# A change to a kernel

A Trainium2 kernel in raw Bass. Each change is traced through the code before it is run; then its result is given, and at the end why.

## The inputs

From the reference program:

~~~python
kernel_name = 'mk_gnn_ffn_d1_gnn_r32_958f5f'
~~~

The reference program's inputs, by name, type and shape:

~~~text
x: float32 [3125, 256]
src: int32 [50000]
dst: int32 [50000]
edge_attr_5: float32 [50000, 5]
node_type_19: int32 [3125]
L0_gnn_Wk: float32 [19, 256, 192]
L0_gnn_bk: float32 [19, 192]
L0_gnn_Wq: float32 [19, 256, 192]
L0_gnn_bq: float32 [19, 192]
L0_gnn_Wv: float32 [19, 256, 192]
L0_gnn_bv: float32 [19, 192]
L0_gnn_Wa: float32 [19, 512, 256]
L0_gnn_ba: float32 [19, 256]
L0_gnn_gamma: float32 [19, 256]
L0_gnn_beta: float32 [19, 256]
L0_gnn_w_time: float32 [32]
L0_gnn_b_time: float32 [32]
L0_ffn_gate_w: float32 [256, 16]
L0_ffn_gate_b: float32 [16]
L0_ffn_w1: float32 [16, 256, 512]
L0_ffn_b1: float32 [16, 512]
L0_ffn_w2: float32 [16, 512, 256]
L0_ffn_b2: float32 [16, 256]
L0_ffn_gamma: float32 [256]
L0_ffn_beta: float32 [256]
~~~

## The kernel

This version passes the check below. Parts that the changes do not touch are left out, as marked.

~~~python
from contextlib import ExitStack
import concourse.bass as bass
from concourse import mybir
P = 128
F32 = mybir.dt.float32
BF16 = mybir.dt.bfloat16
I32 = mybir.dt.int32
ALU = mybir.AluOpType
ACT = mybir.ActivationFunctionType
AX_X = mybir.AxisListType.X
RMAX = bass.bass_isa.ReduceOp.max
NODES = 3125
EDGES = 50000
TILES = -(-NODES // P)
TYPES = 19
IN = 256
KC = IN // P
PROJ = 192
TD = 32
HEADS = 4
DK = 56
HD = HEADS * DK
HEAD_SCALE = 1.0 / 56.0 ** 0.5
EPS = 1e-5
WCOLS = 2 * PROJ + DK
ROW = 2 * HD
# ... lines 27 to 29 left out
EC = 400
HG = 20
C = 4
BLOCKS = 2 * TILES
WIN = 8
WCOL = WIN * C
GMAX = -(-(2 * EDGES // C + BLOCKS + 4 * WIN) // 16) * 16
UNITS = EC // 4
PAD_SLOT = 1.3e7
ROUND = 1.5 * 2.0 ** 23
# ... lines 40 to 46 stand in the diff
EW = KC * FF + FC * IN + FC
class Chain:
    def __init__(self, eng, sem):
        self.eng, self.sem, self.base, self.n = eng, sem, 0, 0
# ... lines 51 to 58 stand in the diff
    def at(self, base):
        self.base, self.n = base, 0
def build(nc, cst, ids, attr, x, types, Wk, Wv, Wq, bk, bv, bq, Wa, ba, gb, wt, bt,
          gate_w, gate_b, ew, b2, fgb, out):
    with ExitStack() as ctx:
        def sb(name, shape, dt=F32):
# ... lines 65 to 76 stand in the diff
        fills_i = sb("fills_i", [P, 4], I32)
# ... lines 78 to 91 stand in the diff
            def __init__(self, at=0):
                self.at = at
            def take(self, *shape, dt=F32):
                n = 1
                for s in shape:
                    n *= s
                words = n if dt != BF16 else (n + 1) // 2
                v = arena[:, self.at:self.at + words]
                self.at += words
                assert self.at <= ARENA, self.at
                if dt != F32:
                    v = v.bitcast(dt)
                if len(shape) == 2:
                    v = v.rearrange("p (a b) -> p a b", a=shape[0])
                elif len(shape) == 3:
                    v = v.rearrange("p (a b c) -> p a b c", a=shape[0], b=shape[1])
                elif len(shape) == 4:
                    v = v.rearrange("p (a b c d) -> p a b c d", a=shape[0], b=shape[1], c=shape[2])
                return v
        bank = [ctx.enter_context(nc.psum_tensor(f"bank{i}", [P, 512], F32)) for i in range(8)]
        s1 = Arena()
        ids_i = s1.take(2, EC, dt=I32)
        tmp_i = s1.take(2, EC, dt=I32)
        idf = s1.take(2, EC)
# ... lines 116 to 122 stand in the diff
        identb = s1.take(P, dt=BF16)
        lohs = s1.take(2, 4, 2, dt=BF16)
        oht = s1.take(2, 4, P)
        junk = s1.take(4, P)
        ohhf = s1.take(4, TILES)
        selp = s1.take(4, 2, TILES)
        selv = s1.take(4, 2)
        rank = s1.take(4)
        rtot = s1.take(4)
        rank_i = s1.take(4, dt=I32)
        quad_i = s1.take(4, dt=I32)
        quad = s1.take(4)
# ... lines 135 to 141 stand in the diff
        maxdeg = s1.take(TILES)
        chunks_i = s1.take(TILES, dt=I32)
        chunks = s1.take(TILES)
        startf = s1.take(BLOCKS + 1)
        fillf = s1.take(4)
        at_hist = s1.at
# ... lines 148 to 156 left out
        bq_rest = s2.take(PROJ - DK)
        xt = s2.take(KC, P)
        xtile = s2.take(2, IN)
        oh_type = s2.take(P)
        kvt = s2.take(ROW)
# ... lines 162 to 184 stand in the diff
        at_b = s4.at
        w_low = s4.take(TYPES, IN)
        xm4 = arena[:, at_b:at_b + TYPES * IN].rearrange("p (t k n) -> p t k n", t=TYPES, k=KC)
        b_out = s4.take(IN)
# ... lines 189 to 213 left out
        gb16 = s5.take(EXPERTS)
        b2_sb = s5.take(IN)
        gt_sb = s5.take(P)
        gstat = s5.take(EXPERTS)
# ... lines 218 to 230 stand in the diff
        def chunk_range(eng, b):
            lo = eng.value_load(start_i[0:1, bass.ds(b, 1)], min_val=0, max_val=GMAX - 64)
            hi = eng.value_load(start_i[0:1, bass.ds(b + 1, 1)], min_val=1, max_val=GMAX - 48)
            return lo, hi
        def chunk_total(eng):
            return eng.value_load(start_i[0:1, BLOCKS:BLOCKS + 1], min_val=BLOCKS, max_val=GMAX - 48)
        def flat(ap):
            return ap.rearrange("p o n -> p (o n)")
        @block.sync
        def _(sp):
            sp.dma_start(con[:, :], cst).then_inc(S["s_con"], 16)
# ... lines 242 to 245 left out
            for k in range(2):
                sp.dma_start(kv[0:1, HD * k:HD * k + HD], zero[0:1, 0:HD]).then_inc(S["s_kvz"], 16)
            for l in range(2):
                sp.wait_ge(S["s_start"], l + 1)
                lo = sp.value_load(fills_i[0:1, 2 * l:2 * l + 1], min_val=0, max_val=GMAX // 16 - 1)
                hi = sp.value_load(fills_i[0:1, 2 * l + 1:2 * l + 2], min_val=1, max_val=GMAX // 16)
                with sp.Fori(lo, hi, 1) as i:
                    sp.dma_start(ell_fill[bass.ds(i, 1), :, :].rearrange("o p w -> (o p) w"),
                                 zero[:, :]).then_inc(S["s_fill"], 16)
            sp.wait_ge(S["s_slot"], 2 * UNITS)
            sp.wait_ge(s_sc[0], 64 * UNITS)
            sp.wait_ge(s_sc[1], 64 * UNITS)
            for k in range(KC):
                sp.dma_start(w_kvq[:, k, :, 0:PROJ], Wk[:, k, :, :]).then_inc(S["s_w"], 16)
                sp.dma_start(w_kvq[:, k, :, PROJ:2 * PROJ], Wv[:, k, :, :]).then_inc(S["s_w"], 16)
                sp.dma_start(w_kvq[:, k, :, 2 * PROJ:WCOLS], Wq[:, k, :, 0:DK]).then_inc(S["s_w"], 16)
                sp.dma_start(q_rest[:, k, :, :], Wq[:, k, :, DK:PROJ]).then_inc(S["s_w"], 16)
            sp.dma_start(b_kvq[0:TYPES, 0:PROJ], bk).then_inc(S["s_w"], 16)
            sp.dma_start(b_kvq[0:TYPES, PROJ:2 * PROJ], bv).then_inc(S["s_w"], 16)
            sp.dma_start(b_kvq[0:TYPES, 2 * PROJ:WCOLS], bq[:, 0:DK]).then_inc(S["s_w"], 16)
            sp.dma_start(bq_rest[0:TYPES, :], bq[:, DK:PROJ]).then_inc(S["s_w"], 16)
            sp.dma_start(typrow_i, types.to_broadcast([P, TILES * P])).then_inc(S["s_typ"], 16)
            with sp.Fori(0, TILES, 1) as t:
                row = sp.snap(t * P + 1)
                sp.wait_ge(S["s_kout"], 3 * t + 3)
                sp.dma_start(kv[bass.ds(row, P), :], kvt).then_inc(S["s_kvw"], 16)
            sp.wait_ge(S["s_kvw"], 16 * TILES)
            total = chunk_total(sp)
            sp.dma_start(wtb[:, 0, :], wt.to_broadcast([P, TD])).then_inc(S["s_wt"], 16)
            sp.dma_start(wtb[:, 1, :], bt.to_broadcast([P, TD])).then_inc(S["s_wt"], 16)
# ... lines 276 to 297 stand in the diff
                    sp.wait_ge(S["s_w4m"], 1)
                sp.dma_start(w_low, Wa[:, KC + k, :, :]).then_inc(s_w4[k], 16)
            sp.dma_start(b_out[0:TYPES, :], ba).then_inc(S["s_gb"], 16)
            sp.dma_start(gb_sb[0:TYPES, :], gb).then_inc(S["s_gb"], 16)
            sp.dma_start(typrow4_i, types.to_broadcast([P, TILES * P])).then_inc(S["s_typ4"], 16)
# ... lines 303 to 308 left out
            sp.dma_start(fgb_sb, fgb.to_broadcast([P, 2 * IN])).then_inc(S["s_w5"], 16)
# ... lines 310 to 323 left out
        def _(pool):
            pool.memset(dummy[:, :], 0.0).then_inc(S["s_hold"], 1)
            def hold(n):
                pool.wait_ge(S["s_hold"], n)
                pool.tensor_tensor(dummy[:, 0:1], dummy[:, 1:2], dummy[:, 2:3], ALU.add).then_inc(S["s_hold"], 1)
            for l in range(2):
# ... lines 330 to 332 left out
                hi = pool.value_load(fills_i[0:1, 2 * l + 1:2 * l + 2], min_val=1, max_val=GMAX // 16)
                pool.wait_ge(S["s_fill"], 16 * hi)
                hold(1 + l * (UNITS + 1))
                with pool.Fori(0, UNITS // 2, 1) as i:
                    for b in range(2):
                        pool.wait_ge(S["s_slot"], 2 * i + b + 1 + l * UNITS)
                        hold(2 * i + b + 2 + l * (UNITS + 1))
                        for c in range(4):
                            pool.indirect_dma_start(
                                out=ell, out_offset=bass.IndirectOffsetOnAxis(ap=slot[:, b, c:c + 1], axis=0),
                                in_=stage[:, b, c, :], in_offset=None, bounds_check=GMAX * C * P - 1,
                                oob_is_err=False).then_inc(s_sc[b], 16)
            total = chunk_total(pool)
# ... lines 346 to 371 stand in the diff
            act.wait_ge(S["s_attr"], 16)
            for l in range(2):
                for k, src in enumerate((0, 1 + l, 2 - l)):
                    act.activation(pay[:, l, :, 1 + k:2 + k], attr_sb[:, :, src:src + 1], ACT.Ln, bias=1.0)\
# ... lines 376 to 386 left out
            def typed_in(t, first=False):
# ... lines 388 to 390 left out
                act.copy(xt, bank[2][:, 0:IN].rearrange("p (k n) -> p k n", k=KC)).then_inc(S["s_xt"], 1)
            def kv_out(t, first=False):
                act.wait_ge(S["s_kmm"], TYPES * (t + 1))
                if not first:
                    act.wait_ge(S["s_kvw"], 16 * t)
                act.copy(kvt[:, 0:PROJ], bank[3][:, 0:PROJ]).then_inc(S["s_kout"], 1)
                act.copy(kvt[:, HD:HD + PROJ], bank[3][:, PROJ:2 * PROJ]).then_inc(S["s_kout"], 1)
                act.copy(flat(qs[:, bass.ds(t, 1), :]), bank[3][:, 2 * PROJ:WCOLS]).then_inc(S["s_kout"], 1)
            typed_in(0, True)
            typed_in(1)
            kv_out(0, True)
            with act.Fori(1, TILES - 1, 1) as t:
# ... lines 403 to 429 stand in the diff
                    act.wait_ge(S["s_m4"], TYPES * t)
                act.copy(xt4, bank[2][:, 0:IN].rearrange("p (k n) -> p k n", k=KC)).then_inc(S["s_xt4"], 1)
            typed_in4(0, True)
            with act.Fori(1, TILES, 1) as t:
# ... lines 434 to 437 left out
            def turned5(t, b):
                act.wait_ge(S["s_tp5"], t + 1)
                src = bank[b][:, 0:IN].rearrange("p (k n) -> p k n", k=KC)
                act.copy(tt5[:, b, :, :], src)
                act.copy(xn2t[:, :, bass.ds(t * P, P)], src).then_inc(S["s_t5"], 1)
# ... lines 443 to 447 left out
            act.activation(top[:, 3, :], top[:, 2, :], ACT.Exp).then_inc(S["s_e5d"], 1)
            with act.Fori(0, TILES, 1) as t:
                act.wait_ge(S["s_gtp"], t + 1)
                act.copy(gt_sb[0:EXPERTS, :], bank[2][0:EXPERTS, 0:P]).then_inc(S["s_gt"], 1)
            def relu(e, b, gi, first=False):
                it = (2 * e + b) * NG + gi
                hb = (b * NG + gi) % 2
                for f in range(FC):
                    for hh in range(2):
# ... lines 457 to 459 left out
                        act.activation(ht[:, hb, f, hh * HALF:(hh + 1) * HALF], bank[2 * (f % 2) + hh][:, 0:HALF],
                                       ACT.Relu, bias=wexp[:, b, EW - FC + f:EW - FC + f + 1]).then_inc(S["s_relu"], 1)
# ... lines 462 to 471 left out
        def _(pe):
            def counts(n, b, l, first=False):
# ... lines 474 to 476 left out
                for c in range(HG):
                    last = pe.matmul(bank[b][:, c * TILES:(c + 1) * TILES], ohl[:, b, c, :],
                                     ohh[:, b, c, 0:TILES], start=True, stop=True)
                last.then_inc(S["s_hps"], 1)
            def places(i, b, l):
# ... lines 482 to 486 left out
                for c in range(4):
                    pe.matmul(bank[4 + b][:, c * P:(c + 1) * P], lohs[:, b, c, 0:1].to_broadcast([P, P]),
                              identb, start=True, stop=False)
                    last = pe.matmul(bank[4 + b][:, c * P:(c + 1) * P], lohs[:, b, c, 1:2].to_broadcast([P, P]),
                                     identb, start=False, stop=True)
                last.then_inc(S["s_copy"], 1)
                pe.wait_ge(S["s_oht"], n)
                for c in range(4):
                    pe.matmul(bank[6 + b][:, (2 * c) * TILES:(2 * c + 1) * TILES], oht[:, b, c, :],
                              flat(excl[:, bass.ds((2 * i + b) * 4 + c, 1), :]), start=True, stop=True)
                    last = pe.matmul(bank[6 + b][:, (2 * c + 1) * TILES:(2 * c + 2) * TILES], oht[:, b, c, :],
                                     base, start=True, stop=True)
                last.then_inc(S["s_pg"], 1)
# ... lines 500 to 508 left out
            def turn(t, b, first=False):
# ... lines 510 to 512 left out
                for k in range(KC):
                    last = pe.transpose(bank[2][:, k * P:(k + 1) * P], xtile[:, b, k * P:(k + 1) * P], ident)
                last.then_inc(S["s_tp"], 1)
            def typed(t, first=False):
                pe.wait_ge(S["s_ohty"], t + 1)
# ... lines 518 to 520 left out
                for y in range(TYPES):
                    pe.wait_ge(S["s_mask"], TYPES * t + y + 1)
                    for k in range(KC):
                        last = pe.matmul(bank[3][:, 0:WCOLS], xm[:, y, k, :], w_kvq[:, k, y, :], start=False,
                                         stop=(y == TYPES - 1 and k == KC - 1))
                    last.then_inc(S["s_kmm"], 1)
# ... lines 527 to 529 left out
            with pe.Fori(0, (TILES - 3) // 2, 1) as i:
                for b in range(2):
                    turn(2 * i + b + 2, b)
                    typed(2 * i + b + 1)
# ... lines 534 to 551 stand in the diff
                    pe.wait_ge(S["s_xt4"], t)
                for k in range(KC):
                    last = pe.transpose(bank[2][:, k * P:(k + 1) * P], xtile4[:, b, k * P:(k + 1) * P], ident)
                last.then_inc(S["s_tp4"], 1)
            def typed4(t, first=False):
# ... lines 557 to 560 left out
                for y in range(TYPES):
                    pe.wait_ge(S["s_m4"], TYPES * t + y + 1)
                    for k in range(KC):
                        last = pe.matmul(bank[3][:, 0:IN], xm4[:, y, k, :], w_out[:, k, y, :], start=False,
                                         stop=(y == TYPES - 1 and k == KC - 1))
                    last.then_inc(S["s_mm4"], 1)
# ... lines 567 to 581 left out
            def turn5(t, b):
                pe.wait_ge(S["s_x5"], t + 1)
                for k in range(KC):
                    last = pe.transpose(bank[b][:, k * P:(k + 1) * P], xt5[:, b, k * P:(k + 1) * P], ident)
                last.then_inc(S["s_tp5"], 1)
# ... lines 587 to 605 left out
            def hidden(e, b, gi, first=False):
# ... lines 607 to 609 left out
                for f in range(FC):
                    for hh in range(2):
                        if not first or f > 1:
                            pe.wait_ge(S["s_relu"], it * FC * 2 + f * 2 + hh - 3)
                        for k in range(KC):
                            last = pe.matmul(bank[2 * (f % 2) + hh][:, 0:HALF],
# ... lines 616 to 618 left out
                        last.then_inc(S["s_hp"], 1)
            def outs(e, b, gi, first=False):
# ... lines 621 to 623 left out
                for ti in range(TPG):
# ... lines 625 to 629 left out
                    for f in range(FC):
                        last = pe.matmul(place, ht[:, hb, f, ti * P:(ti + 1) * P],
                                         wexp[:, b, KC * FF + f * IN:KC * FF + (f + 1) * IN],
                                         start=(f == 0), stop=(f == FC - 1))
                    last.then_inc(S["s_op"], 1)
# ... lines 635 to 649 left out
        def _(dve):
            ch = Chain(dve, S["s_dve"])
            dve.memset(zero[:, :], 0.0).then_inc(S["s_zero"], 1)
# ... lines 653 to 657 left out
            ch.mark(dve.tensor_copy(idf, ids_i))
            ch.link(dve.tensor_scalar(tmp_i, ids_i, P - 1, None, ALU.bitwise_and))
            ch.link(dve.tensor_copy(lof, tmp_i))
            ch.mark(dve.tensor_copy(lohb[:, :, :, 0], lof))
            ch.link(dve.tensor_scalar(tmp_i, ids_i, 7, None, ALU.logical_shift_right))
            ch.link(dve.tensor_copy(hif, tmp_i))
# ... lines 664 to 669 stand in the diff
                    dve.wait_ge(S["s_hps"], n - 1 + l * GROUPS)
                at = bass.ds(n * HG, HG)
                dve.tensor_tensor(ohl[:, b, :, :], iota.unsqueeze(1).to_broadcast([P, HG, P]),
                                  lof[:, l, at].unsqueeze(2).to_broadcast([P, HG, P]), ALU.is_equal)
                dve.tensor_tensor(ohh[:, b, :, 0:TILES], iota[:, 0:TILES].unsqueeze(1).to_broadcast([P, HG, TILES]),
                                  hif[:, l, at].unsqueeze(2).to_broadcast([P, HG, TILES]), ALU.is_equal)\
# ... lines 676 to 678 left out
            def slots(u, b, l, first=False):
# ... lines 680 to 682 left out
                dve.tensor_scalar(oht[:, b, :, :], bank[2 + b][:, :].rearrange("p (c n) -> p c n", c=4), pidx, None,
                                  ALU.is_equal).then_inc(S["s_oht"], 1)
                for c in range(4):
                    ins = dve.scalar_tensor_tensor(junk[:, c, :], bank[4 + b][:, c * P:(c + 1) * P],
# ... lines 687 to 707 left out
                if not first:
                    dve.wait_ge(s_sc[b], 64 * ((u + l * UNITS) // 2))
# ... lines 710 to 779 left out
            with dve.Fori(0, TILES, 1) as t:
                dve.bn_stats(flat(stats[:, bass.ds(t, 1), :]), flat(xn[:, bass.ds(t, 1), :])).then_inc(S["s_dvs"], 1)
# ... lines 782 to 793 left out
            def tile_in(t, b, first=False):
# ... lines 795 to 797 left out
                dve.tensor_scalar(xtile[:, b, :], tl, mean[:, bass.ds(t, 1)], rstd[:, bass.ds(t, 1)],
                                  ALU.subtract, ALU.mult).then_inc(S["s_xtile"], 1)
                dve.wait_ge(S["s_xtile"], t + 1)
                dve.tensor_scalar(tl, xtile[:, b, :], 0.0, None, ALU.add).then_inc(S["s_xn"], 1)
            def masks(t, first=False):
                if not first:
                    dve.wait_ge(S["s_kmm"], TYPES * (t - 1) + 1)
                dve.tensor_scalar(oh_type[0:TYPES, :], typrow[0:TYPES, bass.ds(t * P, P)], pidx[0:TYPES, :], None,
                                  ALU.is_equal).then_inc(S["s_ohty"], 1)
# ... lines 807 to 822 left out
            masks(TILES - 1)
            dve.wait_ge(S["s_kvw"], 16 * TILES)
            dve.wait_ge(S["s_xn"], TILES)
# ... lines 826 to 921 stand in the diff
            ch.wait()
            ch.link(dve.reciprocal(inv, inv))
            for k in range(KC):
# ... lines 925 to 929 left out
            def tile_in4(t, b, first=False):
                if not first:
                    dve.wait_ge(S["s_tp4"], t - 1)
                for l in range(2):
                    blk = bass.ds(t + l * TILES, 1)
# ... lines 935 to 937 left out
                c4.wait()
                c4.link(dve.tensor_tensor(xtile4[:, b, 0:HD], part[:, 0, :], part[:, 1, :], ALU.add))
                dve.tensor_tensor(xtile4[:, b, HD:IN], flat(esum[:, bass.ds(t, 1), :]),
                                  flat(esum[:, bass.ds(t + TILES, 1), :]), ALU.add).then_inc(S["s_x4"], 1)
            def one_hot4(t):
                dve.tensor_scalar(oh_type4[0:TYPES, :], typrow4[0:TYPES, bass.ds(t * P, P)], pidx[0:TYPES, :], None,
                                  ALU.is_equal).then_inc(S["s_oht4"], 1)
# ... lines 945 to 955 left out
            def residual4(t):
# ... lines 957 to 960 left out
                dve.bn_stats(flat(stats[:, bass.ds(t, 1), :]), tl).then_inc(S["s_bn"], 1)
# ... lines 962 to 1037 left out
            dve.tensor_tensor(top[:, 2, :], top[:, 1, :], top[:, 0, :], ALU.subtract).then_inc(S["s_e5"], 1)
# ... lines 1039 to 1045 left out
            def bias5(t, first=False):
                if not first:
                    dve.wait_ge(S["s_mo"], t)
                dve.tensor_scalar(gstat, flat(gate[:, bass.ds(t, 1), :]), 0.0, None, ALU.add).then_inc(S["s_gst"], 1)
# ... lines 1050 to 1067 left out
            with dve.Fori(0, TILES, 1) as t:
                dve.bn_stats(flat(stats[:, bass.ds(t, 1), :]), flat(moe[:, bass.ds(t, 1), :])).then_inc(S["s_bn"], 1)
# ... lines 1070 to 1078 left out
def kernel(x, src, dst, edge_attr_5, node_type_19, L0_gnn_Wk, L0_gnn_bk, L0_gnn_Wq, L0_gnn_bq, L0_gnn_Wv, L0_gnn_bv,
           L0_gnn_Wa, L0_gnn_ba, L0_gnn_gamma, L0_gnn_beta, L0_gnn_w_time, L0_gnn_b_time, L0_ffn_gate_w,
           L0_ffn_gate_b, L0_ffn_w1, L0_ffn_b1, L0_ffn_w2, L0_ffn_b2, L0_ffn_gamma, L0_ffn_beta):
    import numpy as np
    import concourse.bacc as bacc
    from concourse import mybir as mb
    from concourse.bass_utils import run_bass_kernel_spmd as run
    def rows_first(a, *shape):
# ... lines 1087 to 1093 stand in the diff
    attr = edge(edge_attr_5, 0).reshape(P, EC, 5)
    pad_n = TILES * P - NODES
    xp = np.concatenate([np.asarray(x), np.zeros((pad_n, IN), f32)])
    types = np.concatenate([np.asarray(node_type_19), np.zeros(pad_n, np.int32)])[None]
    by_type = lambda w: np.asarray(w).reshape(TYPES, -1, P, w.shape[-1]).transpose(2, 1, 0, 3)
    w1 = np.asarray(L0_ffn_w1).reshape(EXPERTS, KC, P, FF).transpose(0, 2, 1, 3).reshape(EXPERTS, P, KC * FF)
    w2 = np.asarray(L0_ffn_w2).reshape(EXPERTS, FC, P, IN).transpose(0, 2, 1, 3).reshape(EXPERTS, P, FC * IN)
    b1 = np.asarray(L0_ffn_b1).reshape(EXPERTS, FC, P).transpose(0, 2, 1)
    ins = dict(
        cst=cst, ids=ids, attr=attr, x=xp, types=types, Wk=by_type(L0_gnn_Wk), Wv=by_type(L0_gnn_Wv),
# ... lines 1104 to 1119 left out
~~~

## The check

Each version is built for the chip and then run in the instruction-level simulator with its race detector on. The run must end, and the outputs must be finite and agree with the reference within bounds. A version can fail by a data race, a semaphore race, a deadlock, NaN or inf, wrong values, a read of memory that it has not written, or a refusal by the build. The simulator fills memory that was never written with NaN and refuses most reads of bytes that still belong to an earlier tile.

## Change 1, to the kernel above

~~~diff
--- before.py
+++ after.py
@@ -40,7 +40,13 @@
 TWO_PI = 6.283185307179586
 PEN = -1e30
 MINIT = -1e20
-PVW = HEADS * (DK + 1) + TD
+SUMW = HEADS * (DK + 1)
+PVW = SUMW + TD
+PAY = 5
+PCOL = 2 * C
+PW = 3 * TD
+AHEAD = WIN // 2 + 2
+RING = 4
 TPG = 5
 NG = TILES // TPG
 HALF = TPG * P // 2
@@ -51,8 +57,8 @@
     def mark(self, ins):
         ins.then_inc(self.sem, 1)
         self.n += 1
-    def wait(self):
-        self.eng.wait_ge(self.sem, self.base + self.n)
+    def wait(self, n=None):
+        self.eng.wait_ge(self.sem, self.base + (self.n if n is None else n))
     def link(self, ins):
         self.mark(ins)
         self.wait()
@@ -65,12 +71,13 @@
             return ctx.enter_context(nc.sbuf_tensor(name, shape, dt))
         def sem(name):
             return ctx.enter_context(nc.semaphore(name))
-        ell = nc.dram_tensor("ell", [GMAX * C * P, 4], F32, kind="Internal").ap()
+        ell = nc.dram_tensor("ell", [GMAX * C * P, PAY], F32, kind="Internal").ap()
         kv = nc.dram_tensor("kv", [TILES * P + 1, ROW], F32, kind="Internal").ap()
         ell_fill = ell.rearrange("(n p r) w -> n p (r w)", p=P, r=16 * C)
         ell_win = ell.rearrange("(n i p c) w -> n p i (c w)", i=WIN, p=P, c=C)
-        con = sb("con", [P, 3 * P + 1])
+        con = sb("con", [P, 3 * P + 1 + 4 * PCOL])
         ident, iota, tri, pidx = con[:, 0:P], con[:, P:2 * P], con[:, 2 * P:3 * P], con[:, 3 * P:3 * P + 1]
+        embsel = con[:, 3 * P + 1:]
         xn = sb("xn", [P, TILES, IN])
         qs = sb("qs", [P, TILES, DK])
         start_i = sb("start_i", [P, BLOCKS + 1], I32)
@@ -78,14 +85,15 @@
         stats = sb("stats", [P, TILES, 6])
         lnv = sb("lnv", [P, 6, TILES])
         mean, rstd = lnv[:, 0, :], lnv[:, 5, :]
-        acc = sb("acc", [P, BLOCKS, HEADS, DK + 1])
-        esum = sb("esum", [P, BLOCKS, TD])
-        zero = sb("zero", [P, 256])
+        acc_all = sb("acc", [P, BLOCKS, PVW])
+        acc = acc_all[:, :, 0:SUMW].rearrange("p b (h d) -> p b h d", h=HEADS)
+        esum = acc_all[:, :, SUMW:PVW]
+        zero = sb("zero", [P, 16 * C * PAY])
         dummy = sb("hold_in", [P, 4])
         init_done = sb("init_done", [P, 1])
         ones = sb("ones", [P, TILES])
         ones_row = sb("ones_row", [1, P])
-        accflat = acc[:, :, :, :].rearrange("p a b c -> p (a b c)")
+        accflat = acc_all[:, :, :].rearrange("p a b -> p (a b)")
         ARENA = 26600
         arena = sb("arena", [P, ARENA])
         class Arena:
@@ -116,7 +124,7 @@
         hif = s1.take(2, EC)
         lohb = s1.take(2, EC, 2, dt=BF16)
         lof = s1.take(2, EC)
-        pay = s1.take(2, EC, 4)
+        pay = s1.take(2, EC, PAY)
         pay_i = pay.bitcast(I32)
         ohl = s1.take(2, HG, P, dt=BF16)
         ohh = s1.take(2, HG, TILES + 1, dt=BF16)
@@ -135,7 +143,7 @@
         padp = s1.take(4)
         slotf = s1.take(4)
         slot = s1.take(2, 4, dt=I32)
-        stage = s1.take(2, 4, 4)
+        stage = s1.take(2, 4, PAY)
         stage_i = stage.bitcast(I32)
         base = s1.take(TILES)
         deg = s1.take(TILES)
@@ -162,23 +170,24 @@
         typrow = accflat[:, 0:TILES * P]
         typrow_i = typrow.bitcast(I32)
         s3 = Arena()
-        payw = s3.take(2 * WCOL, 4)
+        payw = s3.take(RING * WCOL, PAY)
         payw_i = payw.bitcast(I32)
         emb = s3.take(2 * WCOL, 3, TD)
-        rnd = s3.take(WCOL, 3, TD)
-        valid = s3.take(2 * WCOL)
+        piece = s3.take(P)
+        piecet = s3.take(P)
+        rnd = s3.take(2, C * PW)
+        embw = s3.take(PCOL, 3, TD)
+        embb = s3.take(PCOL, 3, TD)
         penal = s3.take(2 * WCOL)
-        idx = [s3.take(C, dt=I32) for _ in range(2)]
-        rows = [s3.take(C, ROW) for _ in range(2)]
+        roundc = s3.take(1)
+        idx = [s3.take(C, dt=I32) for _ in range(4)]
+        rows = s3.take(4 * C, ROW)
         qe = s3.take(C, DK)
         prod = s3.take(C, HEADS, DK)
-        att = s3.take(C, HEADS)
-        cmax = s3.take(HEADS)
-        mrun = s3.take(HEADS)
-        mnew = s3.take(HEADS)
+        att = [s3.take(C + 1, HEADS) for _ in range(2)]
         ex = [s3.take(C + 1, HEADS) for _ in range(2)]
-        pe_ = [s3.take(C + 1, HEADS) for _ in range(2)]
-        pv = [s3.take(C, PVW) for _ in range(2)]
+        pv = [s3.take(C + 1, SUMW) for _ in range(2)]
+        pvh = [v.rearrange("p c (h d) -> p c h d", h=HEADS) for v in pv]
         wtb = s3.take(2, TD)
         s4 = Arena()
         w_out = s4.take(KC, TYPES, IN)
@@ -218,13 +227,14 @@
         fgb_sb = s5.take(2 * IN)
         names = """s_con s_ids s_attr s_x s_wt s_w s_typ s_out s_dve s_ln s_sq s_zero s_oh s_hps s_hcp s_deg s_mdeg
             s_start s_rows s_copy s_oht s_pg s_slot s_hold s_fill s_kvz s_log s_xtile s_tp s_xt s_mask s_kmm s_kout
-            s_kvw s_ohty s_payw s_idx s_gap0 s_gap1 s_ang s_dvw s_emb s_ex s_pe s_pvd s_dv3 s_pa0 s_pa1 s_g0 s_g1
+            s_kvw s_ohty s_payw s_idx s_gap s_ang s_dvw s_emb s_ex s_pe s_pvd s_dv3 s_pa0 s_pa1 s_g0 s_g1 s_g2 s_g3 s_pvc s_ptp s_ptc s_pang s_rnd s_pen
             s_pool3 s_sc0 s_sc1 s_agg s_init s_dvf s_dvs s_xn
             s_last s_w40 s_w41 s_w4m s_gb s_typ4 s_x4 s_tp4 s_xt4 s_m4 s_mm4 s_y4 s_oht4
             s_bn s_xraw s_gbp s_z4 s_x5 s_tp5 s_t5 s_w5 s_gps s_lg s_xn2 s_e5 s_e5d s_gst s_gtp
             s_gt s_b2p s_hp s_relu s_op s_acc5 s_we0 s_we1 s_o5 s_dv4 s_mo""".split()
         S = {n: sem(n) for n in names}
-        s_g, s_gap, s_pa, s_sc = ([S[f"{n}{i}"] for i in range(2)] for n in ("s_g", "s_gap", "s_pa", "s_sc"))
+        s_pa, s_sc = ([S[f"{n}{i}"] for i in range(2)] for n in ("s_pa", "s_sc"))
+        s_g = [S[f"s_g{i}"] for i in range(4)]
         s_we, s_w4 = [S["s_we0"], S["s_we1"]], [S["s_w40"], S["s_w41"]]
         block = ctx.enter_context(nc.Block())
         GROUPS = EC // HG
@@ -276,22 +286,24 @@
             def window(w, at):
                 sp.dma_start(payw[:, at, :].rearrange("p (i c) w -> p i (c w)", c=C),
                              ell_win[w, :, :, :].rearrange("o p i w -> (o p) i w")).then_inc(S["s_payw"], 16)
-            window(slice(0, 1), slice(0, WCOL))
-            sp.wait_ge(S["s_payw"], 16)
-            window(slice(1, 2), slice(WCOL, 2 * WCOL))
-            angles_done, indices_done, loaded = (sp.alloc_register(n) for n in ("ang", "ind", "load"))
-            with sp.Fori(2, (total - 1) // WIN + 2, 1) as w:
-                at, w_at = sp.snap((w % 2) * WCOL), sp.snap(w)
-                sp.reg_mov(angles_done, w - 1)
-                sp.reg_mov(indices_done, WIN * (w - 1))
+            for w in range(RING - 1):
+                if w:
+                    sp.wait_ge(S["s_payw"], 16 * w)
+                window(slice(w, w + 1), slice(w * WCOL, (w + 1) * WCOL))
+            pieces_done, indices_done, loaded = (sp.alloc_register(n) for n in ("pieces", "indices", "loaded"))
+            with sp.Fori(RING - 1, (total - 1) // WIN + 3, 1) as w:
+                at, w_at = sp.snap((w % RING) * WCOL), sp.snap(w)
+                sp.reg_mov(pieces_done, (WIN // 2) * (w - RING + 2))
+                sp.reg_mov(indices_done, WIN * (w - RING + 2))
                 sp.reg_mov(loaded, 16 * w)
-                sp.wait_ge(S["s_ang"], angles_done)
+                sp.wait_ge(S["s_pvc"], pieces_done)
+                sp.wait_ge(S["s_pen"], pieces_done)
                 sp.wait_ge(S["s_idx"], indices_done)
                 sp.wait_ge(S["s_payw"], loaded)
                 window(bass.ds(w_at, 1), bass.ds(at, WCOL))
             sp.wait_ge(S["s_last"], 1)
             sp.wait_ge(S["s_pool3"], 1)
-            sp.wait_ge(S["s_payw"], 16 * ((total + WIN - 1) // WIN + 1))
+            sp.wait_ge(S["s_payw"], 16 * ((total + WIN - 1) // WIN + 2))
             for k in range(KC):
                 sp.dma_start(w_out[:, k, :, :], Wa[:, k, :, :]).then_inc(s_w4[k], 16)
                 if k:
@@ -346,26 +358,29 @@
             pool.wait_ge(S["s_kvw"], 16 * TILES)
             pool.wait_ge(S["s_kvz"], 32)
             HELD = 1 + 2 * (UNITS + 1)
-            def gather(g, b):
+            def gather(g, j):
                 pool.wait_ge(S["s_payw"], 16 * (g // WIN + 1))
-                pool.tensor_copy(idx[b], payw_i[:, bass.ds((g % (2 * WIN)) * C, C), 0:1]
+                pool.tensor_copy(idx[j], payw_i[:, bass.ds((g % (RING * WIN)) * C, C), 0:1]
                                  .rearrange("p c o -> p (c o)")).then_inc(S["s_idx"], 1)
                 pool.wait_ge(S["s_idx"], g + 1)
                 hold(g + HELD)
                 for c in range(C):
                     pool.indirect_dma_start(
-                        out=rows[b][:, c, :], out_offset=None, in_=kv,
-                        in_offset=bass.IndirectOffsetOnAxis(ap=idx[b][:, c:c + 1], axis=0)).then_inc(s_g[b], 16)
-            for b in range(2):
-                gather(b, b)
-            with pool.Fori(1, (total + 1) // 2, 1) as h:
-                for b in range(2):
-                    pool.wait_ge(S["s_pvd"], 2 * h + b - 1)
-                    pool.wait_ge(s_g[b], 16 * C * h)
-                    gather(2 * h + b, b)
-            for b in range(2):
-                pool.wait_ge(s_g[b], 16 * C * ((total + 1) // 2))
-            hold(HELD + 2 * ((total + 1) // 2))
+                        out=rows[:, j * C + c, :], out_offset=None, in_=kv,
+                        in_offset=bass.IndirectOffsetOnAxis(ap=idx[j][:, c:c + 1], axis=0)).then_inc(s_g[j], 16)
+            for j in range(4):
+                if j == 3:
+                    pool.wait_ge(S["s_pvd"], 1)
+                gather(j, j)
+            rounds = (total + 5) // 4
+            with pool.Fori(1, rounds, 1) as h:
+                for j in range(4):
+                    pool.wait_ge(S["s_pvd"], 4 * h + j - 2)
+                    pool.wait_ge(s_g[j], 16 * C * h)
+                    gather(4 * h + j, j)
+            for j in range(4):
+                pool.wait_ge(s_g[j], 16 * C * rounds)
+            hold(HELD + 4 * rounds)
             pool.memset(dummy[:, 3:4], 0.0).then_inc(S["s_pool3"], 1)
         @block.scalar
         def _(act):
@@ -403,27 +418,67 @@
                 typed_in(t + 1)
                 kv_out(t)
             kv_out(TILES - 1)
-            def cosines(w, at):
-                act.wait_ge(S["s_ang"], w + 1)
+            def piece_in(i):
+                act.wait_ge(S["s_payw"], 16 * (i // (WIN // 2) + 1))
+                if not (isinstance(i, int) and i == 0):
+                    act.wait_ge(S["s_ptp"], i)
+                act.copy(piece[:, 0:PCOL * PAY], payw[:, bass.ds((i % (RING * WIN // 2)) * PCOL, PCOL), :]
+                         .rearrange("p c w -> p (c w)")).then_inc(S["s_pvc"], 1)
+            def piece_turned(i):
+                act.wait_ge(S["s_ptp"], i + 1)
+                if not (isinstance(i, int) and i == 0):
+                    act.wait_ge(S["s_pang"], i)
+                act.copy(piecet[0:PCOL * PAY, :], bank[2][0:PCOL * PAY, 0:P]).then_inc(S["s_ptc"], 1)
+            def rounded(i):
+                act.wait_ge(S["s_pang"], i + 1)
+                if not (isinstance(i, int) and i == 0):
+                    act.wait_ge(S["s_ang"], i)
+                act.activation(rnd[:, 0, :], bank[3][:, 0:C * PW], ACT.Identity, bias=roundc)
+                act.activation(rnd[:, 1, :], bank[4][:, 0:C * PW], ACT.Identity, bias=roundc).then_inc(S["s_rnd"], 1)
+            def cosines(w):
+                act.wait_ge(S["s_ang"], (WIN // 2) * (w + 1))
+                at = bass.ds((w % 2) * WCOL, WCOL)
                 act.activation(emb[:, at, :, :], emb[:, at, :, :], ACT.Sin, scale=-TWO_PI).then_inc(S["s_emb"], 1)
-            def attend(g, b):
-                act.wait_ge(s_g[b], 16 * C * (g // 2 + 1))
+            def embed_rows(g, j):
+                act.wait_ge(s_g[j], 16 * C * (g // 4 + 1))
                 act.wait_ge(S["s_emb"], g // WIN + 1)
                 src = emb[:, bass.ds((g % (2 * WIN)) * C, C), 1, :]
                 for k in range(2):
-                    act.copy(rows[b][:, :, HD * k + PROJ:HD * k + HD], src).then_inc(s_gap[b], 1)
-                act.wait_ge(S["s_ex"], g + 1)
-                act.activation(pe_[b], ex[b], ACT.Exp, scale=HEAD_SCALE).then_inc(S["s_pe"], 1)
-            cosines(0, slice(0, WCOL))
-            with act.Fori(0, BLOCKS, 1) as blk:
-                lo, hi = chunk_range(act, blk)
-                with act.Fori(lo, hi, 1) as g:
-                    with act.If(g % 2 == 0):
+                    act.copy(rows[:, j * C:(j + 1) * C, HD * k + PROJ:HD * k + HD], src).then_inc(S["s_gap"], 1)
+            def exponentials(g, b):
+                act.wait_ge(S["s_ex"], g + 2)
+                act.activation(pvh[b][:, :, :, DK], ex[b], ACT.Exp, scale=HEAD_SCALE).then_inc(S["s_pe"], 1)
+            def attend(g, j):
+                exponentials(g, j % 2)
+                embed_rows(g + 2, (j + 2) % 4)
+                if j % 2 == 0:
+                    piece_in(g // 2 + AHEAD + 2)
+                else:
+                    piece_turned(g // 2 + AHEAD + 2)
+                    rounded(g // 2 + AHEAD + 1)
+            act.wait_ge(S["s_init"], 1)
+            for i in range(AHEAD + 2):
+                piece_in(i)
+                piece_turned(i)
+                if i < AHEAD + 1:
+                    rounded(i)
+            cosines(0)
+            embed_rows(0, 0)
+            embed_rows(1, 1)
+            total = chunk_total(act)
+            with act.Fori(0, total, 1) as g:
+                with act.If(g % 2 == 0):
+                    with act.If(g % 4 == 0):
                         attend(g, 0)
                     with act.Else():
+                        attend(g, 2)
+                    with act.If(g % WIN == 2):
+                        cosines((g + 2 * AHEAD) // WIN)
+                with act.Else():
+                    with act.If(g % 4 == 1):
                         attend(g, 1)
-                    with act.If(g % WIN == WIN // 2):
-                        cosines(g // WIN + 1, bass.ds(((g // WIN + 1) % 2) * WCOL, WCOL))
+                    with act.Else():
+                        attend(g, 3)
             def typed_in4(t, first=False):
                 act.wait_ge(S["s_tp4"], t + 1)
                 if not first:
@@ -534,18 +589,41 @@
             turn(TILES - 1, (TILES - 1) % 2)
             typed(TILES - 2)
             typed(TILES - 1)
+            def piece_turn(i):
+                pe.wait_ge(S["s_pvc"], i + 1)
+                if not (isinstance(i, int) and i == 0):
+                    pe.wait_ge(S["s_ptc"], i)
+                pe.transpose(bank[2][:, 0:P], piece, ident).then_inc(S["s_ptp"], 1)
+            def piece_angles(i):
+                pe.wait_ge(S["s_ptc"], i + 1)
+                if not (isinstance(i, int) and i == 0):
+                    pe.wait_ge(S["s_ang"], i)
+                for k in range(2):
+                    last = pe.matmul(bank[3 + k][:, 0:C * PW], piecet[0:PCOL * PAY, :],
+                                     embw[0:PCOL * PAY, k * C:(k + 1) * C, :, :].rearrange("p c k d -> p (c k d)"),
+                                     start=True, stop=True)
+                last.then_inc(S["s_pang"], 1)
             def chunk(g, b):
-                pe.wait_ge(S["s_pvd"], g + 1)
+                pe.wait_ge(S["s_pvd"], g + 2)
                 for c in range(C):
-                    last = pe.matmul(bank[b][:, 0:PVW], ident, pv[b][:, c, :], start=(c == 0), stop=(c == C - 1))
+                    pe.matmul(bank[b][:, 0:SUMW], ident, pv[b][:, c, :], start=(c == 0), stop=(c == C - 1))
+                for c in range(C):
+                    last = pe.matmul(bank[b][:, SUMW:PVW], ident,
+                                     flat(emb[:, bass.ds((g % (2 * WIN)) * C + c, 1), 0, :]),
+                                     start=(c == 0), stop=(c == C - 1))
                 last.then_inc(s_pa[b], 1)
             total = chunk_total(pe)
             pe.wait_ge(S["s_init"], 1)
+            for i in range(AHEAD + 2):
+                piece_turn(i)
+                piece_angles(i)
             with pe.Fori(0, total, 1) as g:
                 with pe.If(g % 2 == 0):
                     chunk(g, 0)
+                    piece_turn(g // 2 + AHEAD + 2)
                 with pe.Else():
                     chunk(g, 1)
+                    piece_angles(g // 2 + AHEAD + 2)
             def turn4(t, b, first=False):
                 pe.wait_ge(S["s_x4"], t + 1)
                 if not first:
@@ -664,6 +742,7 @@
             ch.mark(dve.tensor_scalar(lohb[:, :, :, 1], hif, float(P), None, ALU.mult))
             for l in range(2):
                 ch.mark(dve.tensor_scalar(pay_i[:, l, :, 0], ids_i[:, 1 - l, :], 1.0, None, ALU.add))
+                ch.mark(dve.memset(pay[:, l, :, PAY - 1], 1.0))
             ch.wait()
             def one_hots(n, b, l, first=False):
                 if not first:
@@ -826,96 +905,124 @@
             dve.wait_ge(S["s_wt"], 32)
             ch.mark(dve.memset(acc[:, :, :, :], 0.0))
             ch.mark(dve.memset(esum[:, :, :], 0.0))
-            ch.mark(dve.memset(pe_[1], 1.0))
+            ch.mark(dve.memset(rows[:, 3 * C:4 * C, :], 0.0))
+            ch.mark(dve.memset(roundc, ROUND))
+            ch.mark(dve.memset(piece, 0.0))
+            for b in range(2):
+                ch.mark(dve.memset(pv[b], 0.0))
             ch.mark(dve.tensor_scalar(wtb[:, 1, :], wtb[:, 1, :], TWO_PI / 4, None, ALU.add))
             ch.wait()
-            ch.mark(dve.tensor_scalar(wtb, wtb, 1.0 / TWO_PI, None, ALU.mult))
-            dve.memset(bank[1][:, :], 0.0).then_inc(s_pa[1], 1)
-            dve.wait_ge(s_pa[1], 1)
-            ch.link(dve.memset(mrun, MINIT))
+            for b in range(2):
+                ch.mark(dve.memset(pvh[b][:, C, :, DK], 1.0))
+            ch.link(dve.tensor_scalar(wtb, wtb, 1.0 / TWO_PI, None, ALU.mult))
+            for k, emb_part in enumerate((embw, embb)):
+                sel = (embsel[:, 0:3 * PCOL].rearrange("p (c k) -> p c k", c=PCOL) if k == 0
+                       else embsel[:, 3 * PCOL:4 * PCOL].unsqueeze(2).to_broadcast([P, PCOL, 3]))
+                ch.mark(dve.tensor_tensor(emb_part, sel.unsqueeze(3).to_broadcast([P, PCOL, 3, TD]),
+                                          wtb[:, k, :].unsqueeze(1).unsqueeze(1).to_broadcast([P, PCOL, 3, TD]),
+                                          ALU.mult))
+            ch.wait()
+            ch.link(dve.tensor_tensor(embw, embw, embb, ALU.add))
+            for b in range(2):
+                dve.memset(bank[b][:, :], 0.0).then_inc(s_pa[b], 1)
+                dve.wait_ge(s_pa[b], 1)
+            dve.memset(ex[0], 0.0).then_inc(S["s_ex"], 1)
+            dve.wait_ge(S["s_ex"], 1)
             dve.memset(init_done[:, :], 0.0).then_inc(S["s_init"], 1)
-            def angles(w, at):
-                dve.wait_ge(S["s_payw"], 16 * (w + 1))
-                em = emb[:, at, :, :]
-                shape = [P, WCOL, 3, TD]
-                dve.tensor_scalar(valid[:, at], payw_i[:, at, 0], 0.0, None, ALU.is_gt)
-                dve.tensor_scalar(penal[:, at], payw_i[:, at, 0], 0.0, PEN, ALU.is_equal, ALU.mult)
-                dve.tensor_tensor(em, payw[:, at, 1:4].unsqueeze(3).to_broadcast(shape),
-                                  wtb[:, 0, :].unsqueeze(1).unsqueeze(1).to_broadcast(shape), ALU.mult)\
-                    .then_inc(S["s_dvw"], 1)
-                dve.wait_ge(S["s_dvw"], 3 * w + 1)
-                dve.tensor_tensor(em, em, wtb[:, 1, :].unsqueeze(1).unsqueeze(1).to_broadcast(shape), ALU.add)\
-                    .then_inc(S["s_dvw"], 1)
-                dve.wait_ge(S["s_dvw"], 3 * w + 2)
-                dve.tensor_scalar(rnd, em, ROUND, ROUND, ALU.add, ALU.subtract).then_inc(S["s_dvw"], 1)
-                dve.wait_ge(S["s_dvw"], 3 * w + 3)
-                dve.tensor_tensor(em, rnd, em, ALU.subtract).then_inc(S["s_ang"], 1)
+            def angles(i):
+                at = bass.ds((i % WIN) * PCOL, PCOL)
+                dve.wait_ge(S["s_rnd"], i + 1)
+                if not (isinstance(i, int) and i == 0):
+                    dve.wait_ge(S["s_pen"], i)
+                dve.tensor_scalar(penal[:, at], payw_i[:, bass.ds((i % (RING * WIN // 2)) * PCOL, PCOL), 0], 0.0, PEN,
+                                  ALU.is_equal, ALU.mult).then_inc(S["s_pen"], 1)
+                for k in range(2):
+                    ins = dve.scalar_tensor_tensor(
+                        emb[:, bass.ds((i % WIN) * PCOL + k * C, C), :, :].rearrange("p c k d -> p (c k d)"),
+                        rnd[:, k, :], ROUND, bank[3 + k][:, 0:C * PW], ALU.subtract, ALU.subtract)
+                ins.then_inc(S["s_ang"], 1)
             def fold(prev, b):
-                tot = acc[:, bass.ds(prev, 1), :, :].rearrange("p o h d -> p (o h) d")
-                es = flat(esum[:, bass.ds(prev, 1), :])
-                c3.link(dve.tensor_tensor(tot, tot, pe_[b][:, C, :].unsqueeze(2).to_broadcast([P, HEADS, DK + 1]),
-                                          ALU.mult))
-                c3.mark(dve.tensor_tensor(tot, tot, bank[b][:, 0:PVW - TD].rearrange("p (h d) -> p h d", h=HEADS),
-                                          ALU.add))
-                c3.mark(dve.tensor_tensor(es, es, bank[b][:, PVW - TD:PVW], ALU.add))
-            def chunk(g, b, tile, prev):
+                c3.link(scale(prev, b))
+                c3.mark(add(prev, b))
+            def scale(prev, b):
+                tot = acc_all[:, bass.ds(prev, 1), 0:SUMW].rearrange("p o (h d) -> p (o h) d", h=HEADS)
+                return dve.tensor_tensor(tot, tot, pvh[b][:, C, :, DK].unsqueeze(2).to_broadcast([P, HEADS, DK + 1]),
+                                         ALU.mult)
+            def add(prev, b):
+                tot = flat(acc_all[:, bass.ds(prev, 1), :])
+                return dve.tensor_tensor(tot, tot, bank[b][:, 0:PVW], ALU.add)
+            def chunk(g, b, own, prev2):
                 at = bass.ds((g % (2 * WIN)) * C, C)
-                own = flat(qs[:, bass.ds(tile, 1), :])
                 dve.wait_ge(S["s_emb"], g // WIN + 1)
-                c3.mark(dve.tensor_scalar(qe[:, :, 0:DK - TD], own[:, 0:DK - TD].unsqueeze(1).to_broadcast([P, C, DK - TD]),
-                                          0.0, None, ALU.add))
-                c3.link(dve.tensor_tensor(qe[:, :, DK - TD:DK], emb[:, at, 2, :],
+                c3.mark(dve.tensor_tensor(qe[:, :, DK - TD:DK], emb[:, at, 2, :],
                                           own[:, DK - TD:DK].unsqueeze(1).to_broadcast([P, C, TD]), ALU.add))
-                dve.wait_ge(s_gap[b], 2 * (g // 2) + 2)
-                keys = rows[b][:, :, 0:HD].rearrange("p c (h d) -> p c h d", h=HEADS)
-                vals = rows[b][:, :, HD:ROW].rearrange("p c (h d) -> p c h d", h=HEADS)
-                c3.link(dve.tensor_tensor(prod, keys, qe.unsqueeze(2).to_broadcast([P, C, HEADS, DK]), ALU.mult))
-                c3.link(dve.tensor_reduce(att, prod, AX_X, ALU.add))
-                c3.link(dve.tensor_tensor(att, att, penal[:, at].unsqueeze(2).to_broadcast([P, C, HEADS]), ALU.add))
-                c3.link(dve.tensor_reduce(cmax, att.rearrange("p c h -> p h c"), AX_X, ALU.max))
-                c3.link(dve.tensor_tensor(mnew, mrun, cmax, ALU.max))
-                c3.mark(dve.tensor_tensor(ex[b][:, 0:C, :], att, mnew.unsqueeze(1).to_broadcast([P, C, HEADS]),
-                                          ALU.subtract))
-                dve.tensor_tensor(ex[b][:, C, :], mrun, mnew, ALU.subtract).then_inc(S["s_ex"], 1)
+                dve.wait_ge(s_pa[b], g // 2 + 1)
+                c3.mark(scale(prev2, b))
+                c3.wait(1)
+                dve.wait_ge(S["s_gap"], 2 * g + 2)
+                keys = rows[:, bass.ds((g % 4) * C, C), 0:HD].rearrange("p c (h d) -> p c h d", h=HEADS)
+                c3.mark(dve.tensor_tensor(prod, keys, qe.unsqueeze(2).to_broadcast([P, C, HEADS, DK]), ALU.mult))
+                c3.wait(2)
+                c3.mark(add(prev2, b))
+                c3.wait(3)
                 dve.wait_ge(S["s_ex"], g + 1)
-                c3.mark(dve.tensor_copy(mrun, mnew))
-                dve.wait_ge(s_pa[1 - b], g // 2 + 1)
-                fold(prev, 1 - b)
+                c3.mark(dve.tensor_reduce(att[b][:, 0:C, :], prod, AX_X, ALU.add))
+                values_before(g, 1 - b)
+                c3.wait(5)
+                c3.mark(dve.tensor_tensor(att[b][:, 0:C, :], att[b][:, 0:C, :],
+                                          penal[:, at].unsqueeze(2).to_broadcast([P, C, HEADS]), ALU.add))
+                if b == 0:
+                    angles(g // 2 + AHEAD)
+                c3.wait(6)
+                c3.link(dve.tensor_reduce(att[1 - b][:, C, :], att[b].rearrange("p c h -> p h c"), AX_X, ALU.max))
+                dve.tensor_tensor(ex[b], att[b], att[1 - b][:, C, :].unsqueeze(1).to_broadcast([P, C + 1, HEADS]),
+                                  ALU.subtract).then_inc(S["s_ex"], 1)
+            def values_before(g, b):
                 dve.wait_ge(S["s_pe"], g + 1)
-                w3 = pv[b][:, :, 0:PVW - TD].rearrange("p c (h d) -> p c h d", h=HEADS)
-                c3.mark(dve.tensor_tensor(w3[:, :, :, 0:DK], vals, pe_[b][:, 0:C, :].unsqueeze(3)
-                                          .to_broadcast([P, C, HEADS, DK]), ALU.mult))
-                c3.mark(dve.tensor_copy(w3[:, :, :, DK], pe_[b][:, 0:C, :]))
-                dve.tensor_tensor(pv[b][:, :, PVW - TD:PVW], emb[:, at, 0, :],
-                                  valid[:, at].unsqueeze(2).to_broadcast([P, C, TD]), ALU.mult).then_inc(S["s_pvd"], 1)
+                vals = rows[:, bass.ds(((g + 3) % 4) * C, C), HD:ROW].rearrange("p c (h d) -> p c h d", h=HEADS)
+                dve.tensor_tensor(pvh[b][:, 0:C, :, 0:DK], vals, pvh[b][:, 0:C, :, DK].unsqueeze(3)
+                                  .to_broadcast([P, C, HEADS, DK]), ALU.mult).then_inc(S["s_pvd"], 1)
             c3 = Chain(dve, S["s_dv3"])
-            PER = 14
+            PER = 7
+            for i in range(AHEAD):
+                angles(i)
+            dve.memset(ex[1], 0.0).then_inc(S["s_pe"], 1)
             total = chunk_total(dve)
-            prev_reg = dve.alloc_register("prev_block")
-            dve.reg_mov(prev_reg, 0)
-            angles(0, slice(0, WCOL))
+            before, before2 = (dve.alloc_register(n) for n in ("block_before", "block_before2"))
+            dve.reg_mov(before, 0)
+            dve.reg_mov(before2, 0)
             with dve.Fori(0, 2, 1) as l:
                 with dve.Fori(0, TILES, 1) as tile:
                     blk = l * TILES + tile
                     lo, hi = chunk_range(dve, blk)
-                    dve.memset(mrun, MINIT).then_inc(S["s_dv3"], 1)
+                    own = flat(qs[:, bass.ds(tile, 1), :])
+                    dve.wait_ge(S["s_ex"], lo + 1)
+                    c3.at(lo * PER + blk * 3)
+                    for b in range(2):
+                        c3.mark(dve.memset(att[b][:, C, :], MINIT))
+                    c3.mark(dve.tensor_scalar(qe[:, :, 0:DK - TD], own[:, 0:DK - TD].unsqueeze(1)
+                                              .to_broadcast([P, C, DK - TD]), 0.0, None, ALU.add))
                     with dve.Fori(lo, hi, 1) as g:
-                        with dve.If(g % WIN == 1):
-                            dve.wait_ge(S["s_pvd"], g)
-                            angles(g // WIN + 1, bass.ds(((g // WIN + 1) % 2) * WCOL, WCOL))
-                        prev = dve.snap(prev_reg, min_val=0, max_val=BLOCKS - 1)
+                        prev2 = dve.snap(before2, min_val=0, max_val=BLOCKS - 1)
                         for b in range(2):
                             with (dve.Else() if b else dve.If(g % 2 == 0)):
-                                c3.at(g * PER + blk + 1)
-                                chunk(g, b, tile, prev)
+                                c3.at(g * PER + (blk + 1) * 3)
+                                chunk(g, b, own, prev2)
                                 assert c3.n == PER, c3.n
-                        dve.reg_mov(prev_reg, blk)
+                        dve.reg_mov(before2, before)
+                        dve.reg_mov(before, blk)
+            prev2 = dve.snap(before2, min_val=0, max_val=BLOCKS - 1)
             for b in range(2):
-                with (dve.Else() if b else dve.If(total % 2 == 1)):
+                with (dve.Else() if b else dve.If(total % 2 == 0)):
+                    c3.at(total * PER + BLOCKS * 3)
                     dve.wait_ge(s_pa[b], total // 2 + 1)
-                    c3.at(total * PER + BLOCKS)
-                    fold(BLOCKS - 1, b)
-            dve.wait_ge(S["s_dv3"], total * PER + BLOCKS + 3)
+                    fold(prev2, b)
+                    values_before(total, 1 - b)
+                    dve.wait_ge(s_pa[1 - b], (total + 1) // 2 + 1)
+                    c3.wait()
+                    fold(BLOCKS - 1, 1 - b)
+            dve.memset(ex[1], 0.0).then_inc(S["s_pvd"], 4)
+            dve.wait_ge(S["s_dv3"], total * PER + BLOCKS * 3 + 4)
             dve.wait_ge(S["s_pool3"], 1)
             ch.mark(dve.tensor_scalar(inv, acc[:, :, :, DK], 1e-16, None, ALU.add))
             dve.memset(init_done[:, :], 0.0).then_inc(S["s_last"], 1)
@@ -1087,7 +1194,9 @@
         return a
     f32 = np.float32
     a = np.arange(P)
-    cst = np.concatenate([np.eye(P), np.broadcast_to(a, (P, P)), (a[None, :] < a[:, None]), a[:, None]], 1).astype(f32)
+    r, c, k = a[:, None, None], np.arange(PCOL)[None, :, None], np.arange(3)[None, None, :]
+    emb_sel = np.concatenate([(r == c * PAY + k + 1).reshape(P, -1), (r == c * PAY + PAY - 1).reshape(P, -1)], 1)
+    cst = np.concatenate([np.eye(P), np.broadcast_to(a, (P, P)), (a[None, :] < a[:, None]), a[:, None], emb_sel], 1).astype(f32)
     pad_e = P * EC - EDGES
     edge = lambda v, fill: np.concatenate([np.asarray(v), np.full((pad_e,) + v.shape[1:], fill, np.asarray(v).dtype)])
     ids = np.stack([edge(dst, 4095).reshape(P, EC), edge(src, 4095).reshape(P, EC)], 1)
~~~

### Trace

1. Hunks in order.
   - Constants: SUMW=228, PVW=260, PAY=5, PCOL=8, PW=96, AHEAD=6, RING=4. `Chain.wait` takes a count.
   - `ell` rows get 5 words, `con` grows by 32 columns, `zero` becomes 320, and `acc`/`esum` share `acc_all`.
   - s1: `pay` and `stage` are 5 wide. s3: `payw` ring of 4, `piece`, `piecet`, `embw`, `rows` of 4 slots, two `att`, and `pv` with a fifth row.
   - Semaphores `s_g0..3`, `s_pvc`, `s_ptp`, `s_ptc`, `s_pang`, `s_rnd`, `s_pen`.
   - SP: window loop. Pool: gathers four deep. ACT: pieces, rounding, cosines, exponentials. PE: transposes in bank 2, angles in banks 3 and 4, and sums in banks 0 and 1.
   - DVE: set-up, `angles`, the delayed chunk pipeline, and the tail. Host: selector constants.

2. Space. s3 adds up as 640+6144+256+768+1536+64+1+16+7168+224+896+80+2280+64 = 20137 words, under 26600. The named SBUF tensors are 417+6400+1400+51+4+150+150+13000+320+4+1+25+128+26600 = 48650 words, or 194600 bytes. The Trainium skill's SBUF page gives about 208 KiB usable, so it fits. The printed parts of s1 come to about 14050 words, and a 10000-word `hist` leaves more than 2000; the rest of s1 is left out.

3. Mathematics of the angles. Row c*5+k+1 carries w and row c*5+4 carries b; `memset(pay[:, l, :, PAY - 1], 1.0)` supplies the one. A padding entry has all five words 0, so its angle and sine are 0, which replaces `valid`. ACT gives em+ROUND and DVE computes (rnd-ROUND)-em, as before. K is 40 partitions and the output is 384 fp32, inside one bank. Columns 40:128 of `piece` are zeroed before `s_init`. The copy into `stage` is in left-out lines.

4. PSUM groups. Does the second `start` in `chunk` damage columns 0:228? The first group has already stopped. The PSUM page says `first_mm` clears bits and not data, so those sums stay.

5. Gathers. Gather G overwrites chunk G-4's row slot and waits for `s_pvd` >= G-2. `values_before(G-3)` is the increment that reaches G-2 and the last reader of chunk G-4. For G=3, `s_pvd` >= 1 protects the zeroed slot. The last G is at most T+4 (T = total), so `s_pvd` >= T+2 is needed; the tail's increment of 4 brings the count to T+5. This closes.

6. DVE chain. The marks per chunk are qe 1, scale 2, prod 3, add 4, reduce 5, penalty 6 and max 7, so PER=7. Each read-after-write has its wait: `c3.wait(1)` before prod, 2 before add, 3 before reduce, 5 before the penalty and 6 before max. The block's three marks are covered by the first chunk's `c3.wait(1)`. The tail makes 4 marks, matching `+ 4`.

7. Overwriting of `emb`. At even g, `angles(g // 2 + AHEAD)` overwrites chunks g-4 and g-3. `s_pa[b] >= g // 2 + 1` includes one memset, so PE has finished chunk g-2, and in program order g-3 too. ACT's read is covered by `s_gap` >= 2g+2. `exponentials(g)` writes `pv[b]` after `s_ex` >= g+2, which follows DVE's wait for PE chunk g-2.

8. Start-up. DVE does angles 0..5. PE's `piece_angles(6)` waits for `s_ang` >= 6, which is met. `piece_angles(7)` needs 7, from `angles(6)` in chunk 0. Of `s_pang` and `s_ang`, ACT's preamble needs only 7 and 6, so these two counts let cosines(0) and both `embed_rows` proceed. Chunk 0 then reaches `angles(6)` with `s_rnd`=7. No cycle.

9. Middle trip. At g=1 PE runs chunk(1), then `piece_angles(8)` with `s_ang` >= 8. The eighth increment is `angles(7)`, in DVE chunk 2. DVE chunk 2 needs `s_rnd` >= 8 from ACT at g=1 and `s_pa[0]` >= 2 from PE chunk 0, both reachable. In general PE at odd g depends on DVE chunk g+1. Is there such a chunk on the last trip?

10. Last trip, T even, say T=350. DVE increments `s_ang` 6 times before the loop and once per even g, 175 times: 181 in all. PE at g=349 runs `piece_angles(349 // 2 + 8)` = `piece_angles(182)`, whose `pe.wait_ge(S["s_ang"], i)` asks for 182. The DVE tail is `fold`, `values_before`, `fold`, with no `angles`. Nothing else increments `s_ang`. PE therefore stops before `turn4`, and the next phase cannot run.

11. Last trip, T odd, say T=351. DVE makes 6+176 = 182 increments. The last odd g is 349, which again asks for 182, and it is met. At g=350 PE runs only `piece_turn(183)`, whose `s_ptc` >= 183 is met by ACT at g=349. So step 10 depends on the parity of T.

12. What fixes the parity? `start_i` comes from the drawn degrees, and its lines are left out. The DVE tail handles both parities with `If(total % 2 == 0)` and `Else`, so nothing printed forces T odd. T sums fifty per-block chunk counts, so either parity is about equally likely.

13. Remaining ends. ACT at g=T-1 (even T) needs `s_pang` >= T/2+7 from PE's g=T-3 and `s_ang` >= T/2+6; both are met. The last piece lies in window ((T-1)//2+8)//4 <= (T-1)//8+2, the last one that SP loads. Whether the fill covers chunks up to T+23 depends on left-out lines; the limits GMAX-48 and GMAX//16 leave three fill units of room. cosines at g=8m+2 needs 4m+8 angles, exactly what chunk g supplies.

14. Weighing. The memory orderings close, and the numbers look equivalent. One fault remains: for an even total, PE waits for one `s_ang` increment more than DVE ever gives. It is certain on every schedule if T is even and absent if T is odd. The most likely failure is therefore a hang at the end of the attention loop; a pass requires an odd total and well-behaved `stage` and fill lines.

Verdict before the run: it deadlocks (chance of passing: 45 in 100).

### Result

The version failed with a data race.

~~~text
RaceCondition: Single-core race (core 0)
WRITE(arena) without proper synchronization with prior op READ(arena) which is Activation instruction #2014, but this WRITE is only synchronized with Activation instructions through #2012. The current op is SDMA packets on HWDGE queue of SP (qSPDynamicHW) engines 0,1,2,3,4,5,6,7,8,9,10,11,12,13,14,15 (#117 on engine 0).
Prior Instruction I-1105 : ACT TensorCopy out=[dt.float32@arena_set+15217:[[26600, 128], [448, 4], [1, 32]]] in=[dt.float32@arena_set:R[Activation_tmp_1103][[26600, 128], [96, 4], [1, 32]]]  update:S[s_gap]++1
Current Instruction I-229 :  SP DMACopy wait:S[s_payw]>=R[SP_tmp_226] out=[dt.float32@arena_set:[[26600, 128], [1, 4864]]] in=[dt.float32@in_Wa_dram_set:[[19456, 128], [1, 4864]]] queue=qSPDynamicHW mode=Copy oob_is_err=True cce_op=AluOpType.bypass single_packet=False ant_dge_precooked=True  update:S[s_w40]+=16
~~~

## Trying a fix

SP's `w_out` load (I-229) overwrites `emb` while ACT instruction #2014, I-1105, is ordered only through #2012. Output offset 15217 is `rows` base 9425 plus 5376 plus 416: slot 3, second copy of `embed_rows(g + 2, ...)`. At g = T-1 this look-ahead handles chunk T+1, which DVE never consumes. The tail's `s_pe` wait covers only the preceding exponential. Slot 3 also gives T = 2 mod 4, so step 10's missing `s_ang` increment is real. Look-ahead work on `piece`, `piecet`, `rnd`, `emb` and `embw` is likewise unjoined. The DVE tail must supply the missing angle piece and wait for all trailing counts before `s_last`. Waiting before the +4 also protects a spare gather into slot T % 4 when T = 3 mod 4.

~~~diff
--- before.py
+++ after.py
@@ -1022,4 +1022,11 @@
                     c3.wait()
                     fold(BLOCKS - 1, 1 - b)
+                    if b == 0:
+                        angles(total // 2 + AHEAD)
+            dve.wait_ge(S["s_gap"], 2 * total + 4)
+            dve.wait_ge(S["s_emb"], (total + 5) // WIN + 1)
+            dve.wait_ge(S["s_rnd"], total // 2 + AHEAD + 1)
+            dve.wait_ge(S["s_ptp"], (total + 1) // 2 + AHEAD + 2)
+            dve.wait_ge(S["s_pang"], total // 2 + AHEAD + 2)
             dve.memset(ex[1], 0.0).then_inc(S["s_pvd"], 4)
             dve.wait_ge(S["s_dv3"], total * PER + BLOCKS * 3 + 4)
~~~

For even T the added `angles` finds `s_rnd` = T/2+7 and raises `s_ang` to T/2+7, releasing PE's last `piece_angles`. The five waits equal the final counts for both parities, so `s_last` follows all look-ahead accesses. None depends on the tail's +4: gather T+1 needs only `s_pvd` >= T-1. The risks are a miscounted wait, or a later race or value error in left-out lines that the early stop hid. Chance of passing: 77 in 100.

The patched version passed the check.

The pass confirms that the patched tail orders SP's load after ACT's look-ahead; it tested the extra `angles` and the waits only together, and no chip ran it. It cures the fault and gives up the overlap of DVE's closing work with unused look-ahead. The cause errs on the spare gather: `embed_rows(T)` precedes `exponentials(T-1)`, so `values_before(T)` and the +4 already ordered it.

## Why change 1 failed

The rule is the missing semaphore edge in the code: a write that reuses arena bytes must be ordered after every earlier access to those bytes by another engine, directly or through a chain of waits. The skill's overview calls unsynchronised access to the same memory a real hazard.

Before the change, ACT embedded chunk g itself, and DVE's `s_gap[b]` wait for that chunk covered its copies, so no embedding copy ran past the last chunk. The reported read feeds an unused slot, but an unwaited `rounded` writes inside `w_out`, so a chip could be harmed (not run).

The trace in hindsight. Step 14's "The memory orderings close" and "One fault remains" were false, and a pass did not follow from an odd total either. Step 7 tested reuse of `emb` only inside the loop, and step 13 tested the last look-ahead work only for deadlock. No step asked who waits for `embed_rows(T+1)` before `s_last` frees the arena. Comparing the 2T of DVE's last `s_gap` wait with the 2T+4 produced would have raised the question.

The hang of step 10 is real in the code, since T is even here. The patched version lacks it, because it adds `angles(total // 2 + AHEAD)` when b == 0; no run tested that line alone. SP does not depend on the stalled PE wait before loading `w_out`, so the race was met first. Ranking the hang first overlooked that the race needs no particular parity. Step 12's even odds on parity were a guess.

To carry over. When a pipeline is made to run ahead of its consumer and its buffers are reused by a later phase, compare each look-ahead semaphore's final value with the highest value waited for before the release signal. Where the wait falls short, look for another wait that orders the same access, and check the counts for both parities of the trip count.
